# A change to a kernel

A Trainium2 kernel in raw Bass. Each change is traced through the code before it is run; then its result is given, and at the end why.

## The inputs

From the reference program:

~~~python
kernel_name = 'mk_gnn_resnorm_d1_gnn_r32_ce6c53'
~~~

The reference program's inputs, by name, type and shape:

~~~text
x: float32 [3125, 128]
src: int32 [53125]
dst: int32 [53125]
edge_attr_64: float32 [53125, 64]
L0_gnn_u: float32 [1, 4]
L0_gnn_W1: float32 [192, 128]
L0_gnn_b1: float32 [128]
L0_gnn_g1: float32 [128]
L0_gnn_be1: float32 [128]
L0_gnn_W2: float32 [256, 256]
L0_gnn_b2: float32 [256]
L0_gnn_g2: float32 [256]
L0_gnn_be2: float32 [256]
L0_gnn_Wl: float32 [256, 128]
L0_gnn_bl: float32 [128]
~~~

## The kernel

This version passes the check below. Parts that the changes do not touch are left out, as marked.

~~~python
from contextlib import ExitStack
import concourse.bass as bass
from concourse import mybir
F32 = mybir.dt.float32
BF16 = mybir.dt.bfloat16
I32 = mybir.dt.int32
ALU = mybir.AluOpType
ACT = mybir.ActivationFunctionType
AX_X = mybir.AxisListType.X
P = 128
EPS = 1e-5
TINY = 1e-20
TILES = 4
GROUP = TILES * P
U = 4
KEEP = 3
WIN = 64
# ... lines 18 to 36 stand in the diff
    assert NAGG >= N + WIN and NI % 2 == 0
    CH = 4 * PN
    CHUNKS = [(c, min(CH, N - c)) for c in range(0, N, CH)]
    NC = len(CHUNKS)
    DVE_MEAN = 2
    DVE_RELU = 4
    BATCH = [(t, min(4, NT - t)) for t in range(0, NT, 4)]
# ... lines 44 to 50 stand in the diff
    ctx = ExitStack()
    with ctx:
        def sb(name, shape, dt=F32):
            return ctx.enter_context(nc.sbuf_tensor(name, shape, dt))
        def pb(name, shape):
            return ctx.enter_context(nc.psum_tensor(name, shape, F32))
        def sem(name):
            return ctx.enter_context(nc.semaphore(name))
        GF = TILES * F
        res = sb("res", [P, NI * KEEP * GF])
        work = sb("work", [P, 6, GF])
        away = work[:, 0, :]
        sq = work[:, 4:6, :]
# ... lines 64 to 71 stand in the diff
        agg = sb("agg", [P, NAGG])
        cnt = sb("cnt", [P, NAGG])
        srci = sb("srci", [P, TILES, NG], I32)
        loc = sb("loc", [P, TILES, NG])
        basei = sb("basei", [1, NG], I32)
        ident = sb("ident", [P, P])
        w1x = sb("w1x", [P, F])
        w1e = sb("w1e", [P, 2, F])
        iota = sb("iota", [P, WIN])
        ones = sb("ones", [P, 1])
        onesb = sb("onesb", [P, P], BF16)
        epsc = sb("epsc", [P, 1])
        col = sb("col", [P, 24])
        cntc = sb("cntc", [P, NT])
        rowc = sb("rowc", [1, 4])
        rowi = sb("rowi", [1, 4], I32)
# ... lines 88 to 94 stand in the diff
        wsum = srci[:, :, :].rearrange("p j g -> p (j g)").bitcast(F32)[:, 0:U * WIN].rearrange(
            "p (q w) -> p q w", q=U)
        giota = hotb[:, :, :].rearrange("p q w -> p (q w)").bitcast(F32)
        at = NI * KEEP * GF
        def tail(n):
            nonlocal at
# ... lines 101 to 111 stand in the diff
        sgn = tail(F)
        gbc = tail(F)
        near = 0
# ... lines 115 to 118 left out
        h2 = head(H2 * N)
        xn = head(NT * F)
        w2 = head(H2 * P)
        wl = head(H2 * F)
        blr = head(F)
        zo = head(NT * F)
        h2r = head(H2 * N)
        z = head(NT * F)
# ... lines 127 to 129 left out
        bs3 = head(NT * 6)
        mv3 = head(NT * 2)
        rs3 = head(NT)
        nm3 = head(NT)
# ... lines 134 to 145 stand in the diff
        psS = pb("psS", [P, 512])
        psX = pb("psX", [P, 512])
        psA = [psH[0], psH[1], psC[0], psC[1]]
        negu = psX[:, 0:F].unsqueeze(1).broadcast_to([P, TILES, F])
        BANK = [psT[0], psT[1], psS] + psA
# ... lines 151 to 158 stand in the diff
        s_wsgn = sem("w1_signed")
        s_dv = sem("dve_chain")
# ... lines 161 to 180 stand in the diff
        h_ready = sem("h_ready")
        sq_ready = sem("sq_ready")
        h_summed = sem("h_summed")
# ... lines 184 to 187 left out
        cnt_ps = sem("cnt_psum_ready")
# ... lines 189 to 240 left out
        C_SUM, C_G, C_BE, C_B1, C_M, C_Q, C_V, C_SD, C_R, C_S, C_T, C_U, C_AG, C_NU = range(14)
        k2 = col[:, 14:20]
        def c(i, n=1):
            return col[:, i:i + n]
# ... lines 245 to 252 left out
        def first(i, q, back_by):
            return isinstance(i, int) and U * i + q < back_by
        def normalise(act, b, zv, zov):
            t0, n = BATCH[b]
# ... lines 257 to 260 left out
        def counts_out(q):
            q.dma_start(cntc[0:PN, :], cnt[0:1, 0:N]).then_inc(s_cc, 16)
        def counts_to_dram(q):
            q.wait_ge(s_rc, 2)
            q.dma_start(rc_dram.rearrange("(p t) -> p t", t=NT), cntc[0:PN, :]).then_inc(s_rcd, 16)
# ... lines 266 to 271 left out
        def invert_counts(dve):
# ... lines 273 to 275 left out
            dve.reciprocal(cntc[0:PN, :], cntc[0:PN, :]).then_inc(s_rc, 1)
        def general(dve, resg):
# ... lines 278 to 282 left out
            dve.wait_ge(hot_saved, 16 * NI)
# ... lines 284 to 286 left out
            dve.tensor_tensor(loc[:, :, :], loc[:, :, :],
                              psT[0][:, 0:NG].unsqueeze(1).broadcast_to([P, TILES, NG]), ALU.add).then_inc(g_iota, 1)
            with dve.Fori(0, NI) as i:
                for q in range(U):
# ... lines 291 to 297 left out
                    with dve.Fori(0, NB) as b:
                        dve.wait_ge(g_iota, (NB + 1) * g + b + 2)
                        for j in range(TILES):
                            last = dve.tensor_scalar(ghot[:, j * WIDE:(j + 1) * WIDE], now,
                                                     loc[:, j, bass.ds(g, 1)], None, ALU.is_equal)
                        last.then_inc(g_hot, 1)
                        dve.wait_ge(g_hot, NB * g + b + 1)
                        dve.tensor_scalar(now, now, float(WIDE), None, ALU.add).then_inc(g_iota, 1)
                        dve.wait_ge(g_summed, NB * g + b + 1)
                        a = agg[:, bass.ds(b * WIDE, WIDE)]
                        n = cnt[:, bass.ds(b * WIDE, WIDE)]
                        dve.tensor_tensor(a, a, psH[0][:, 0:WIDE], ALU.add)
                        dve.tensor_tensor(n, n, psH[1][:, 0:WIDE], ALU.add).then_inc(g_added, 1)
                        dve.wait_ge(g_added, NB * g + b + 1)
            none = res[:, NI * KEEP * GF - NAGG:NI * KEEP * GF]
# ... lines 313 to 315 left out
            dve.tensor_scalar(none, none, c(C_U), -1.0, ALU.mult, ALU.mult).then_inc(g_added, 1)
            dve.wait_ge(g_added, NB * NG + 2)
            dve.tensor_tensor(agg[:, :], agg[:, :], none, ALU.add)
            invert_counts(dve)
            dve.drain().then_inc(sums_over, 1)
# ... lines 321 to 332 stand in the diff
            sp.dma_start(w2x, W2[0:F, :]).then_inc(s_cols, 16)
            for k, v in ((C_G, g1), (C_BE, be1), (C_B1, b1)):
                sp.dma_start(c(k), v.rearrange("(p a) -> p a", a=1)).then_inc(s_cols, 16)
# ... lines 336 to 348 stand in the diff
            done = 0
            for part in YSAVES:
                t, n = part[0][0], sum(w for _, w in part)
                done += len(part)
# ... lines 353 to 384 stand in the diff
            wide = sp.value_load(rowi[0:1, 0:1], min_val=0, max_val=N)
            def load_hot(i, par):
                sp.dma_start((hotb, hotb2)[par][:, :, :].rearrange("p q w -> p (q w)"),
                             hot_dram[bass.ds(i, 1), :, :].rearrange("a p w -> (a p) w")
                             ).then_inc(hot_back[par], 16)
            def load_back(i):
# ... lines 391 to 394 left out
                sp.dma_start(resg(i, 0), spill[bass.ds(i + 1, 1), :, :].rearrange("a p f -> (a p) f")
                             ).then_inc(reload, 16)
            h2v = h2.rearrange("p (h t c) -> p h t c", h=H2, t=NT)
            xnv2 = xn[0:PN, :].rearrange("p (t f) -> p t f", t=NT)
# ... lines 399 to 405 stand in the diff
                        sp.dma_start(xnv2[a:b, bass.ds(k * XTP, XTP), :],
                                     x[bass.ds(k * XTP * PN, XTP * PN), :].rearrange("(t p) f -> p t f", p=PN)[a:b]
                                     ).then_inc(s_nodein, 16)
# ... lines 409 to 415 stand in the diff
                                 x[RCN * XTP * PN:N, :].rearrange("(t p) f -> p t f", p=PN)[a:b]).then_inc(s_nodein, 16)
            def load_weights():
                sp.dma_start(w2, W2[F:2 * F, :]).then_inc(s_nodein, 16)
                sp.dma_start(wl.rearrange("p (k c) -> p k c", k=H2), Wl.rearrange("(k p) c -> p k c", k=H2)
                             ).then_inc(s_nodein, 16)
                sp.dma_start(blr[0:PN, :], bl.partition_broadcast(PN)).then_inc(s_nodein, 16)
            with sp.If(wide < WIN):
# ... lines 423 to 446 left out
            with sp.Else():
# ... lines 448 to 458 left out
                with sp.Fori(0, RCN) as k:
# ... lines 460 to 464 left out
            zov = zo[0:PN, :].rearrange("p (t f) -> p t f", t=NT)
            for b, (t, n) in enumerate(BATCH):
                sp.wait_ge(s_zo, t + n)
                for c0, c1 in CUTS:
                    sp.dma_start(ov[c0:c1, t:t + n, :], zov[c0:c1, t:t + n, :]).then_inc(s_out, 16)
# ... lines 470 to 477 stand in the diff
                               pattern=[[-1, P]], channel_multiplier=1).then_inc(s_ident, 1)
            pool.memset(zeros, 0.0).then_inc(s_zr, 1)
            pool.iota(iota[:, :], [[1, WIN]], base=0, channel_multiplier=0,
                      allow_small_or_imprecise_dtypes=True)
            pool.memset(onesb[:, :], 1.0)
            pool.memset(ones[:, :], 1.0)
            pool.memset(epsc[:, :], EPS)
            pool.drain().then_inc(s_set, 1)
            def gather_x(q):
                rows = slot(0, q)
# ... lines 488 to 494 stand in the diff
                if i >= 2:
                    pool.wait_ge(h_ready, g - U + 1)
                if q == KEEP and i:
# ... lines 498 to 512 stand in the diff
            pool.wait_ge(s_idx, 1)
            for i in range(NI):
                for q in range(EARLY if i == 0 else 0, U):
                    gather(i, q)
            def add_window(i, q):
                g = U * i + q
                base = nc.values_load(basei[0:1, bass.ds(g, 1)], engines=(mybir.EngineType.Pool,), min_val=0,
                                      max_val=N, skip_runtime_bounds_check_because="dst holds node numbers")
                pool.wait_ge(wsum_ready, g + 1)
                if not first(i, q, 1):
                    pool.wait_ge(agg_added, g)
                w = agg[:, bass.ds(base, WIN)]
                pool.tensor_tensor(w, w, wsum[:, q, :], ALU.add).then_inc(agg_added, 1)
            wide = pool.value_load(rowi[0:1, 0:1], min_val=0, max_val=N)
            pool.wait_ge(agg_set, 2)
            pool.wait_ge(u_negated, 1)
            pool.tensor_scalar(agg[:, :], agg[:, :], c(C_NU), None, ALU.mult).then_inc(agg_set, 1)
            pool.wait_ge(agg_set, 3)
            with pool.If(wide < WIN):
# ... lines 532 to 534 left out
                with pool.Fori(1, NI // 2) as k:
# ... lines 536 to 542 left out
            for c0, cw in CHUNKS[DVE_MEAN:]:
                pool.tensor_tensor(agg[:, c0:c0 + cw], agg[:, c0:c0 + cw], cnt[:, c0:c0 + cw], ALU.mult
                                   ).then_inc(s_meanp, 1)
# ... lines 546 to 580 stand in the diff
                    last = pe.matmul(psH[b % 2][0:PN, t * F:(t + 1) * F], xtv[:, t0 + t, :], w1x[:, :],
                                     start=True, stop=True)
                last.then_inc(s_yps, 1)
            pe.wait_ge(s_idx, 1)
            pe.wait_ge(s_set, 1)
# ... lines 586 to 612 stand in the diff
                        pe.wait_ge(xg_copied, q - 1)
                    for j in range(TILES):
                        last = pe.transpose(psC[q % 2][:, j * P:(j + 1) * P], slot(0, q)[:, j * F:(j + 1) * F],
# ... lines 616 to 626 stand in the diff
                    for j in range(TILES):
                        last = pe.matmul(psH[q % 2][:, j * F:(j + 1) * F], xgt[q % 2][:, j * P:(j + 1) * P], w1x[:, :],
# ... lines 629 to 646 stand in the diff
                counts(i)
            turn_first(0)
            for q in range(U):
                if q < U - 1:
# ... lines 651 to 659 stand in the diff
            last.then_inc(s_folded, 1)
            pe.wait_ge(s_uin, 1)
            pe.matmul(psX[:, 0:F], work[:, 3, F:2 * F], work[:, 3, 0:F], start=True, stop=True).then_inc(s_ups, 1)
            wide = pe.value_load(rowi[0:1, 0:1], min_val=0, max_val=N)
            def window_sum(i, q):
# ... lines 665 to 667 left out
                if not first(i, q, 4):
                    pe.wait_ge(wsum_ready, g - 3)
                for j in range(TILES):
                    n = min(WIN + BEYOND, (TILES - j) * WIN)
                    last = pe.matmul(psA[q][:, 0:n], mx[:, q, j * F:(j + 1) * F], hotf[:, q, j * WIN:j * WIN + n],
                                     start=(j == 0), stop=(j == TILES - 1))
                last.then_inc(summed, 1)
# ... lines 675 to 681 left out
            with pe.Else():
# ... lines 683 to 685 left out
                with pe.Fori(0, NG) as g:
                    with pe.Fori(0, NB) as b:
# ... lines 688 to 692 left out
                        for j in range(TILES):
                            last = pe.matmul(psH[1][:, 0:WIDE], work[:, 3, F:2 * F],
                                             ghot[:, j * WIDE:(j + 1) * WIDE], start=(j == 0), stop=(j == TILES - 1))
                        last.then_inc(g_summed, 1)
            pe.wait_ge(s_w2s, 1)
            for h in range(H2):
                last = pe.matmul(psX[:, 2 * F + h:2 * F + h + 1], w2[:, h * P:(h + 1) * P], c(C_U), start=True,
                                 stop=True)
            last.then_inc(s_w2s, 1)
# ... lines 702 to 720 left out
            assert len(BATCH) <= len(BANK)
            for b, (t0, n) in enumerate(BATCH):
                pe.wait_ge(s_h2r, b + 1 if b < DVE_RELU else H2 * (b + 1) - DVE_RELU)
                pe.wait_ge(s_h2rd, min(b + 1, DVE_RELU))
                for t in range(n):
                    o = BANK[b][0:PN, t * F:(t + 1) * F]
                    for h in range(H2):
                        n0 = h * N + (t0 + t) * PN
                        last = pe.matmul(o, h2r[:, n0:n0 + PN], wl[:, h * F:(h + 1) * F], start=False,
                                         stop=(t == n - 1 and h == H2 - 1))
                last.then_inc(s_ops, 1)
                if 1 <= b < len(BATCH) - 3:
# ... lines 733 to 757 stand in the diff
                    act.wait_ge(prod_ready, q - 1)
                act.activation(xgt[q % 2], psC[q % 2][:, :], ACT.Copy).then_inc(xg_copied, 1)
            def squares(i, q):
                g = U * i + q
                act.wait_ge(h_ready, g + 1)
                if q == KEEP:
                    act.dma_start(spill[bass.ds(i, 1), :, :].rearrange("a p f -> (a p) f"), away).then_inc(spilled, 16)
                elif q == KEEP - 1:
                    act.wait_ge(hotb_ready, U * i + U)
                    act.dma_start(hot_dram[bass.ds(i, 1), :, :].rearrange("a p w -> (a p) w"),
                                  hotb[:, :, :].rearrange("p q w -> p (q w)")).then_inc(hot_saved, 16)
# ... lines 769 to 804 stand in the diff
            act.wait_ge(s_bn1, 4)
            act.activation(c(C_SD), c(C_V), ACT.Sqrt).then_inc(s_sqrt1, 1)
            mark_edgeless(1)
            wide = act.value_load(rowi[0:1, 0:1], min_val=0, max_val=N)
            def hot_rows(i, q, par, uses):
# ... lines 810 to 812 left out
                if not first(i, q, 4):
                    act.wait_ge(summed, g - 3)
                act.activation(hotf[:, q, :], (hotb, hotb2)[par][:, q, :], ACT.Copy).then_inc(hotf_ready, 1)
            def window_out(i, q):
                g = U * i + q
                act.wait_ge(summed, g + 1)
                if not first(i, q, 4):
                    act.wait_ge(agg_added, g - 3)
                act.activation(wsum[:, q, :], psA[q][:, 0:WIN], ACT.Copy).then_inc(wsum_ready, 1)
# ... lines 822 to 828 left out
            act.wait_ge(prod_ready, NG)
# ... lines 830 to 837 left out
            for n, (c0, cw) in enumerate(CHUNKS):
                act.wait_ge(s_h2, H2 * (n + 1))
# ... lines 840 to 859 left out
            for b, (t0, n) in enumerate(BATCH):
                act.wait_ge(s_rag, b + 1)
                act.activation(rs3[0:PN, t0:t0 + n], m3[:, t0:t0 + n, 1], ACT.Sqrt, bias=epsc[0:PN, :]
# ... lines 863 to 865 left out
            normalise(act, len(BATCH) - 1, zv, zov)
        @block.vector
        def _(dve):
            chain = [0]
            def link(ins):
                chain[0] += 1
                ins.then_inc(s_dv, 1)
                dve.wait_ge(s_dv, chain[0])
            dve.memset(w1e[:, :, :], 0.0).then_inc(s_w, 1)
            dve.memset(cnt[:, :], 0.0)
            dve.wait_ge(s_w1x, 32)
# ... lines 877 to 909 stand in the diff
            dve.memset(col[:, C_M:C_M + 1], 0.0).then_inc(s_idx, 1)
            def onehot_b(i, q):
                g = U * i + q
                if q == 0 and not (isinstance(i, int) and i == 0):
                    dve.wait_ge(cnt_ps, i)
                    dve.wait_ge(hot_saved, 16 * i)
                dve.tensor_tensor(hotb[:, q, :].rearrange("p (j w) -> p j w", j=TILES),
                                  iota[:, :].unsqueeze(1).broadcast_to([P, TILES, WIN]),
                                  loc[:, :, bass.ds(g, 1)].broadcast_to([P, TILES, WIN]), ALU.is_equal).then_inc(hotb_ready, 1)
# ... lines 919 to 926 stand in the diff
                        dve.wait_ge(cnt_added, g)
                    w = cnt[:, bass.ds(bases[q], WIN)]
                    dve.tensor_tensor(w, w, psC[0][:, q * WIN:(q + 1) * WIN], ALU.add).then_inc(cnt_added, 1)
            def make_h(i, q):
                g = U * i + q
                dve.wait_ge(prod_ready, g + 1)
                if isinstance(i, int) and i == 0 and q < EARLY:
                    dve.tensor_copy(slot(i, q), psH[q % 2][:, :]).then_inc(h_ready, 1)
                    return
                dve.wait_ge(gathered[q], 64 * i if q < EARLY else 64 * (i + 1))
                dve.tensor_tensor(slot(i, q), psH[q % 2][:, :], slot(i, q), ALU.add).then_inc(h_ready, 1)
            def sum_h(i, q):
                g = U * i + q
                dve.wait_ge(h_ready, g + 1)
                if not first(i, q, 1):
                    dve.wait_ge(h_summed, g)
                dve.tensor_tensor(psS[:, :], slot(i, q), psS[:, :], ALU.add).then_inc(h_summed, 1)
            def sum_sq(i, q):
# ... lines 945 to 948 left out
                dve.tensor_tensor(psX[:, :], sq[:, q % 2, :], psX[:, :], ALU.add).then_inc(sq_summed, 1)
# ... lines 950 to 952 left out
            def edge_step(i):
                for q in range(U):
                    if isinstance(i, int) and U * i + q == NG - 1:
                        add_counts(i)
                    make_h(i, q)
                    if q < U - 1:
                        onehot_b(i, q + 1)
                    elif not (isinstance(i, int) and i == NI - 1):
                        onehot_b(i + 1, 0)
                    sum_h(i, q)
                    if q == 1 and not (isinstance(i, int) and i == 0):
                        add_counts(i - 1)
                    if isinstance(i, int) and U * i + q == NG - 1:
                        dve.wait_ge(h_summed, NG)
                        dve.wait_ge(sq_summed, NG - 1)
                        fold(0, psS)
# ... lines 969 to 984 stand in the diff
            edge_step(NI - 1)
            dve.wait_ge(sq_summed, NG)
            fold(1, psX)
# ... lines 988 to 993 left out
            bn(dve.tensor_scalar(c(C_M, 2), psT[0][:, 0:2], 1.0 / E, None, ALU.mult))
            bn(dve.tensor_tensor(c(C_V), c(C_M), c(C_M), ALU.mult))
            bn(dve.tensor_tensor(c(C_V), c(C_Q), c(C_V), ALU.subtract))
            bn(dve.tensor_scalar(c(C_V), c(C_V), 0.0, EPS, ALU.max, ALU.add))
            bn(dve.tensor_tensor(c(C_M), c(C_M), c(C_B1), ALU.add))
            bn(dve.tensor_tensor(c(C_M), c(C_B1), c(C_M), ALU.subtract))
# ... lines 1000 to 1002 left out
            dve.wait_ge(spilled, 16 * NI)
            dve.tensor_scalar(work[:, 3, 0:F], ident[:, :], c(C_U), -1.0, ALU.mult, ALU.mult)
            dve.memset(work[:, 3, F:2 * F], 1.0).then_inc(s_uin, 1)
            dve.tensor_scalar(c(C_NU), c(C_U), -1.0, None, ALU.mult).then_inc(u_negated, 1)
# ... lines 1007 to 1032 left out
            dve.tensor_scalar(w2, w2, c(C_S), None, ALU.mult).then_inc(s_w2s, 1)
# ... lines 1034 to 1039 left out
            for n, (c0, cw) in enumerate(CHUNKS):
                for h in range(H2):
# ... lines 1042 to 1044 left out
                    dve.tensor_tensor(hc, BANK[k % len(BANK)][:, 0:cw], hc, ALU.add).then_inc(s_h2, 1)
                dve.wait_ge(s_h2, H2 * n + 1)
# ... lines 1047 to 1068 left out
            for h in range(H2):
                last = dve.scalar_tensor_tensor(out=colh[:, 12 + h:13 + h], in0=colh[:, 14 + h:15 + h],
# ... lines 1071 to 1073 left out
            dve.wait_ge(s_h2, NC * H2)
            for k in range(DVE_RELU + 1):
                for part, n in ((0, k), (1, k - 1)):
# ... lines 1077 to 1083 left out
                    else:
                        dve.wait_ge(s_h2n, n + 1)
                        dve.tensor_scalar(h2r[:, N + c0:N + c0 + cw], hc, 0.0, None, ALU.max).then_inc(s_h2rd, 1)
# ... lines 1087 to 1089 left out
            def out_relu(b):
                t0, n = BATCH[b]
                dve.wait_ge(s_ops, b + 1)
                dve.scalar_tensor_tensor(out=z[0:PN, t0 * F:(t0 + n) * F], in0=BANK[b][0:PN, 0:n * F], scalar=0.0,
                                         in1=xn[0:PN, t0 * F:(t0 + n) * F], op0=ALU.max, op1=ALU.add).then_inc(s_z, 1)
            def row_stats(b):
                t0, n = BATCH[b]
# ... lines 1097 to 1100 left out
            def join_stats(b):
                t0, n = BATCH[b]
# ... lines 1103 to 1106 left out
            def rstd(b):
                t0, n = BATCH[b]
                dve.wait_ge(s_sqrt3, b + 1)
                dve.reciprocal(rs3[0:PN, t0:t0 + n], rs3[0:PN, t0:t0 + n]).then_inc(s_rs, 1)
            def shift(b):
                t0, n = BATCH[b]
                dve.wait_ge(s_rs, b + 1)
                dve.scalar_tensor_tensor(out=nm3[0:PN, t0:t0 + n], in0=m3[:, t0:t0 + n, 0], scalar=-1.0,
                                         in1=rs3[0:PN, t0:t0 + n], op0=ALU.mult, op1=ALU.mult).then_inc(s_ln, 1)
            NBT = len(BATCH)
# ... lines 1117 to 1123 left out
_INS = ['x', 'src', 'dst', 'edge_attr_64', 'L0_gnn_W1', 'L0_gnn_b1', 'L0_gnn_g1', 'L0_gnn_be1', 'L0_gnn_W2',
        'L0_gnn_b2', 'L0_gnn_g2', 'L0_gnn_be2', 'L0_gnn_Wl', 'L0_gnn_bl']
def kernel(**inputs):
    import numpy as np
    import concourse.bacc as bacc
# ... lines 1129 to 1140 stand in the diff
~~~

## The check

Each version is built for the chip and then run in the instruction-level simulator with its race detector on. The run must end, and the outputs must be finite and agree with the reference within bounds. A version can fail by a data race, a semaphore race, a deadlock, NaN or inf, wrong values, a read of memory that it has not written, or a refusal by the build. The simulator fills memory that was never written with NaN and refuses most reads of bytes that still belong to an earlier tile.

## Change 1, to the kernel above

~~~diff
--- before.py
+++ after.py
@@ -18,19 +18,15 @@
 BEYOND = 64
 WIDE = 256
 EARLY = 3
-def gnn_kernel(nc, x, src, dst, ea, W1, b1, g1, be1, W2, b2, g2, be2, Wl, bl, out):
+def gnn_kernel(nc, E, x, xt, src, dst, dst_rows, ea, W1, b1, g1, be1, W2, b2, g2, be2, Wl, bl, out):
     N, F = x.shape
-    E, FE = ea.shape
+    NG, FE = ea.shape[0], ea.shape[1] // 2
     H2 = W2.shape[1] // P
     NT = 25
     PN = N // NT
-    NG = (E + GROUP - 1) // GROUP
     NI = NG // U
     assert F == P and FE * 2 == P and NT * PN == N and NG == NI * U and H2 == 2
-    LAST = E - (NG - 1) * GROUP
-    LP = LAST // TILES
-    LR = LAST - LP * TILES
-    PAD = N
+    assert (NG - 1) * GROUP < E <= NG * GROUP
     YROWS = 25 * P
     NB = (N + WIDE) // WIDE
     NAGG = NB * WIDE
@@ -44,7 +40,7 @@
     XLOADS = [BATCH[0:1], BATCH[1:2], BATCH[2:4], BATCH[4:]]
     YSAVES = [BATCH[0:2], BATCH[2:4], BATCH[4:6], BATCH[6:]]
     ytab = nc.dram_tensor("ytab", (YROWS, F), F32, kind="Internal").ap()
-    h2x_dram = nc.dram_tensor("h2x_dram", (NT, P, H2 * PN), F32, kind="Internal").ap()
+    h2x_dram = nc.dram_tensor("h2x_dram", (P, H2, N), F32, kind="Internal").ap()
     spill = nc.dram_tensor("spill", (NI, P, TILES * F), F32, kind="Internal").ap()
     rc_dram = nc.dram_tensor("rc_dram", (N,), F32, kind="Internal").ap()
     hot_dram = nc.dram_tensor("hot_dram", (NI, P, U * TILES * WIN), BF16, kind="Internal").ap()
@@ -64,8 +60,7 @@
         mx = work[:, 0:4, :]
         back = work[:, 4, :]
         work2 = sb("work2", [P, 4, TILES * WIN])
-        ear = work2[:, 0:2, :]
-        eat = work2[:, 2:4, :]
+        eat = work2
         hotf = work2
         hotb = sb("hotb", [P, U, TILES * WIN], BF16)
         hotb2 = work[:, 5, :].bitcast(BF16).rearrange("p (q w) -> p q w", q=U)
@@ -88,7 +83,6 @@
         RCN = NI // 2 - 5
         XTP = NT // RCN
         CUTS = [(0, PN // 16 * 16), (PN // 16 * 16, PN)]
-        ROWS = [(0, (NG - 1) // 16 * 16), ((NG - 1) // 16 * 16, NG - 1)]
         NODEIN = 16 * ((H2 + len(CUTS)) * (RCN + 1) + 3 + 3 * H2)
         TAB = 16 * (len(CUTS) * len(YSAVES) + 1)
         ghot = work2[:, :, :].rearrange("p q w -> p (q w)")
@@ -101,11 +95,10 @@
             at -= n
             return res[:, at:at + n]
         xt0 = tail(N)
-        xn0 = tail(NT * F)
         ysb = tail(NT * F)
-        srow = tail(GROUP)
+        dsti = tail(TILES * NG)
         drow = tail(GROUP)
-        srowf = tail(GROUP)
+        drowb = tail(P)
         drowf = tail(GROUP)
         rowst = tail(4)
         zeros = tail(F)
@@ -134,12 +127,14 @@
         colh = head(16)
         mv2 = head(2 * H2)
         assert H2 * N + NT * F + (H2 + H2 + 1) * P <= 9 * KEEP * GF and near <= (NI - 3) * KEEP * GF
+        XP = 20
+        XW = XP * NT
+        XN = PN // XP
+        XLAST = (PN - XN * XP) * NT
         w2x = agg[:, 0:H2 * P]
-        h2x = agg[:, H2 * P:H2 * P + H2 * PN]
-        assert H2 * P + H2 * PN <= GF
+        h2x = agg[:, 3 * GF:3 * GF + H2 * XW]
         xgt = [agg[:, (1 + k) * GF:(2 + k) * GF] for k in range(2)]
-        srci0 = agg[:, 3 * GF:3 * GF + EARLY * TILES].bitcast(I32).rearrange("p (g j) -> p g j", g=EARLY)
-        assert NT == NI - 1 and all((i + 1) * KEEP * GF <= NI * KEEP * GF - N + i * PN for i in range(NT))
+        assert XW <= 512 and XLAST and XN + 1 <= (NI * KEEP * GF - N) // (KEEP * GF) - 1
         psT = [pb(f"psT{i}", [P, 512]) for i in range(2)]
         psH = [pb(f"psH{i}", [P, GF]) for i in range(2)]
         psC = [pb(f"psC{i}", [P, GF]) for i in range(2)]
@@ -151,8 +146,8 @@
         s_x = [sem(f"x_loaded{k}") for k in range(len(XLOADS))]
         s_w1x = sem("w1x_loaded")
         s_w = sem("w_loaded")
-        s_rowset = sem("rows_preset")
-        s_rows = sem("rows_loaded")
+        s_rows = sem("dst_loaded")
+        s_src = sem("src_loaded")
         s_cols = sem("cols_loaded")
         s_ident = sem("ident_ready")
         s_pool = sem("pool_chain")
@@ -161,20 +156,16 @@
         s_rowf = sem("rows_as_float")
         s_rowt = sem("rows_turned")
         s_idx = sem("indices_ready")
-        s_xps = sem("x_turned_psum")
-        s_xt = sem("xt_ready")
         s_yps = sem("y_psum")
         s_ysb = sem("y_ready")
         s_zr = sem("zeros_ready")
         s_tab = sem("table_written")
+        x_ps = sem("w2_x_psum")
         x_out = sem("w2_x_copied")
         x_saved = sem("w2_x_saved")
-        ea_loaded = [sem(f"ea_loaded{i}") for i in range(2)]
-        ea_turned = sem("ea_turned")
-        eat_ready = sem("eat_ready")
+        ea_loaded = [sem(f"ea_loaded{i}") for i in range(U)]
         prod_ready = sem("ea_product_ready")
         gathered = [sem(f"gathered{i}") for i in range(U)]
-        s_src0 = sem("first_sources_loaded")
         x_gathered = [sem(f"x_rows_gathered{i}") for i in range(EARLY)]
         xg_turned = sem("x_rows_turned")
         xg_copied = sem("x_rows_copied")
@@ -321,12 +312,10 @@
         block = ctx.enter_context(nc.Block())
         @block.sync
         def _(sp):
-            xv = x.rearrange("(p t) f -> p t f", t=NT)
-            xnv = xn0[0:PN, :].rearrange("p (t f) -> p t f", t=NT)
             for k, part in enumerate(XLOADS):
                 t, n = part[0][0], sum(w for _, w in part)
-                for a, b in CUTS:
-                    sp.dma_start(xnv[a:b, t:t + n, :], xv[a:b, t:t + n, :]).then_inc(s_x[k], 16)
+                sp.dma_start(xt0[:, t * PN:(t + n) * PN].rearrange("f (t p) -> f t p", t=n), xt[:, t:t + n, :]
+                             ).then_inc(s_x[k], 16)
             sp.wait_ge(s_w, 1)
             sp.dma_start(w1e[0:FE, 0, :], W1[F:F + FE, :]).then_inc(s_cols, 16)
             sp.dma_start(w1e[FE:P, 1, :], W1[F:F + FE, :]).then_inc(s_cols, 16)
@@ -336,13 +325,11 @@
             sp.wait_ge(s_zr, 1)
             sp.dma_start(ytab[N:YROWS, :], zeros[0:YROWS - N, :]).then_inc(s_tab, 16)
             def load_ea(i, q):
-                if not first(i, q, 2):
-                    sp.wait_ge(ea_turned, U * i + q - 1)
-                s = ea_loaded[q % 2]
-                sp.dma_start(ear[:, q % 2, :],
-                             ea[bass.ds((i * U + q) * GROUP, GROUP), :].rearrange(
-                                 "(p j) f -> p (j f)", j=TILES)).then_inc(s, 16)
-            for q in range(2):
+                if not first(i, q, U):
+                    sp.wait_ge(prod_ready, U * i + q - U + 1)
+                sp.dma_start(eat[:, q, :], ea[bass.ds(i * U + q, 1), :, :].rearrange("g p e -> (g p) e")
+                             ).then_inc(ea_loaded[q], 16)
+            for q in range(U):
                 load_ea(0, q)
             yv = ytab[0:N, :].rearrange("(p t) f -> p t f", t=NT)
             ysv = ysb[0:PN, :].rearrange("p (t f) -> p t f", t=NT)
@@ -353,32 +340,13 @@
                 sp.wait_ge(s_ysb, done)
                 for a, b in CUTS:
                     sp.dma_start(yv[a:b, t:t + n, :], ysv[a:b, t:t + n, :]).then_inc(s_tab, 16)
-            for q in range(2, U):
-                load_ea(0, q)
             for k, v in enumerate((g2, be2, b2)):
                 for h in range(H2):
                     sp.dma_start(k2[:, 2 * k + h:2 * k + h + 1],
                                  v[h * P:(h + 1) * P].rearrange("(p a) -> p a", a=1)).then_inc(s_nodein, 16)
-            with sp.Fori(1, NI - 1) as i:
+            with sp.Fori(1, NI) as i:
                 for q in range(U):
                     load_ea(i, q)
-            for q in range(U - 1):
-                load_ea(NI - 1, q)
-            sp.wait_ge(ea_turned, NG - 2)
-            sp.wait_ge(s_tab, TAB)
-            e0 = (NG - 1) * GROUP
-            s = ea_loaded[1]
-            sp.dma_start(ear[0:LP, 1, :],
-                         ea[e0:e0 + LP * TILES, :].rearrange("(p j) f -> p (j f)", j=TILES)).then_inc(s, 16)
-            sp.dma_start(ear[LP:LP + 1, 1, 0:LR * FE],
-                         ea[e0 + LP * TILES:E, :].rearrange("(p j) f -> p (j f)", p=1)).then_inc(s, 16)
-            zr = ytab[N:YROWS, :].rearrange("r f -> (r f)")
-            n1 = (TILES - LR) * FE
-            sp.dma_start(ear[LP:LP + 1, 1, LR * FE:],
-                         zr[0:n1].rearrange("(p f) -> p f", p=1)).then_inc(s, 16)
-            n2 = (P - LP - 1) * TILES * FE
-            sp.dma_start(ear[LP + 1:P, 1, :],
-                         zr[n1:n1 + n2].rearrange("(p f) -> p f", f=TILES * FE)).then_inc(s, 16)
             sp.wait_ge(spilled, 16 * NI)
             sp.wait_ge(hot_saved, 16 * NI)
             sp.wait_ge(s_folded, 3)
@@ -399,7 +367,7 @@
             def load_nodes(k, half):
                 for h in range(H2 if half == 0 else 0):
                     sp.dma_start(h2v[:, h, bass.ds(k * XTP, XTP), :],
-                                 h2x_dram[bass.ds(k * XTP, XTP), :, h * PN:(h + 1) * PN].rearrange("t p c -> p t c")
+                                 h2x_dram[:, h, bass.ds(k * XTP * PN, XTP * PN)].rearrange("p (t c) -> p t c", c=PN)
                                  ).then_inc(s_nodein, 16)
                 if half == 1:
                     for a, b in CUTS:
@@ -409,7 +377,7 @@
             def load_rest():
                 for h in range(H2):
                     sp.dma_start(h2v[:, h, RCN * XTP:NT, :],
-                                 h2x_dram[RCN * XTP:NT, :, h * PN:(h + 1) * PN].rearrange("t p c -> p t c")
+                                 h2x_dram[:, h, RCN * XTP * PN:N].rearrange("p (t c) -> p t c", c=PN)
                                  ).then_inc(s_nodein, 16)
                 for a, b in CUTS:
                     sp.dma_start(xnv2[a:b, RCN * XTP:NT, :],
@@ -470,8 +438,6 @@
             sp.wait_ge(s_out, 16 * len(CUTS) * len(BATCH))
         @block.gpsimd
         def _(pool):
-            pool.memset(srow.bitcast(I32), PAD)
-            pool.memset(drow.bitcast(I32), PAD).then_inc(s_rowset, 1)
             pool.memset(ident[:, :], 0.0).then_inc(s_pool, 1)
             pool.wait_ge(s_pool, 1)
             pool.affine_select(out=ident[:, :], in_=ident[:, :], compare_op=ALU.not_equal, fill=1.0, base=0,
@@ -488,7 +454,7 @@
                 for j in range(TILES):
                     pool.indirect_dma_start(
                         rows[:, j * F:(j + 1) * F], None, x,
-                        bass.IndirectOffsetOnAxis(ap=srci0[:, q, j:j + 1], axis=0)
+                        bass.IndirectOffsetOnAxis(ap=srci[:, j, q:q + 1], axis=0)
                     ).then_inc(x_gathered[q], 16)
             def gather(i, q):
                 g = U * i + q
@@ -498,15 +464,15 @@
                     pool.wait_ge(spilled, 16 * i)
                     pool.wait_ge(sq_ready, g - U + 1)
                     pool.wait_ge(h_summed, g - U + 1)
-                if i == NI - 1 and q == 0:
-                    pool.wait_ge(cnt_ps, NT)
+                if (i + 1) * KEEP * GF > NI * KEEP * GF - N and q == 0:
+                    pool.wait_ge(x_ps, XN + 1)
                 rows = res[:, (i * KEEP + q) * GF:(i * KEEP + q + 1) * GF] if q < KEEP else away
                 for j in range(TILES):
                     pool.indirect_dma_start(
                         rows[:, j * F:(j + 1) * F], None, ytab,
                         bass.IndirectOffsetOnAxis(ap=srci[:, j, g:g + 1], axis=0)
                     ).then_inc(gathered[q], 16)
-            pool.wait_ge(s_src0, 16)
+            pool.wait_ge(s_src, 16)
             for q in range(EARLY):
                 gather_x(q)
             pool.wait_ge(s_tab, TAB)
@@ -546,35 +512,18 @@
         @block.tensor
         def _(pe):
             pe.wait_ge(s_ident, 1)
-            def turn_lists():
+            def spread_bases():
                 pe.wait_ge(s_rowf, 2)
-                for k, r in enumerate((srowf, drowf)):
-                    rv = r[0:NG, :].rearrange("g (p j) -> g j p", j=TILES)
-                    for j in range(TILES):
-                        last = pe.transpose((psS, psX)[k][:, j * NG:(j + 1) * NG], rv[:, j, :], ident[0:NG, 0:NG])
-                    last.then_inc(s_rowt, 1)
-                pe.transpose(psT[0][0:1, 0:NG], rowst[0:NG, 0:1], ident[0:NG, 0:NG])
+                pe.matmul(psT[0][:, 0:NG], drowb[0:NG, :], ident[0:NG, 0:NG], start=True, stop=True)
                 pe.transpose(psT[1][0:1, 0:NG], rowst[0:NG, 2:3], ident[0:NG, 0:NG]).then_inc(s_rowt, 1)
-            xv = xn0[0:PN, :].rearrange("p (t f) -> p t f", t=NT)
-            xtv = xt0.rearrange("f (p t) -> f t p", t=NT)
-            def turn_x(b):
-                t0, n = BATCH[b]
-                pe.wait_ge(s_x[next(k for k, part in enumerate(XLOADS) if BATCH[b] in part)], 16 * len(CUTS))
-                if b >= 2:
-                    pe.wait_ge(s_xt, b - 1)
-                for t in range(n):
-                    last = pe.transpose(psC[b % 2][:, t * PN:(t + 1) * PN], xv[:, t0 + t, :], ident[0:PN, 0:PN])
-                last.then_inc(s_xps, 1)
+            xtv = xt0.rearrange("f (t p) -> f t p", t=NT)
             LISTS = len(BATCH) - 1
-            turn_x(0)
             for b, (t0, n) in enumerate(BATCH):
-                if b + 1 < len(BATCH):
-                    turn_x(b + 1)
-                pe.wait_ge(s_xt, b + 1)
+                pe.wait_ge(s_x[next(k for k, part in enumerate(XLOADS) if BATCH[b] in part)], 16)
                 if b == 0:
                     pe.wait_ge(s_wsgn, 1)
                 if b == LISTS:
-                    turn_lists()
+                    spread_bases()
                 if b >= 2:
                     pe.wait_ge(s_ysb, b - 1)
                 for t in range(n):
@@ -586,27 +535,14 @@
             pe.wait_ge(s_wsgn, 2)
             def product(i, q):
                 g = U * i + q
-                pe.wait_ge(ea_loaded[q % 2], 16 * (2 * i + q // 2 + 1) if not (isinstance(i, int) and g == NG - 1)
-                           else 16 * (2 * i + q // 2 + 4))
-                if not first(i, q, 2):
-                    pe.wait_ge(eat_ready, g - 1)
-                for b in range(2):
-                    last = pe.transpose(psT[q % 2][:, b * P:(b + 1) * P], ear[:, q % 2, b * P:(b + 1) * P], ident[:, :])
-                last.then_inc(ea_turned, 1)
-                pe.wait_ge(eat_ready, g + 1)
+                pe.wait_ge(ea_loaded[q], 16 * (i + 1))
                 if not first(i, q, 2):
                     pe.wait_ge(h_ready, g - 1)
                 for b in range(2):
-                    last = pe.matmul(psH[q % 2][:, b * 2 * F:(b + 1) * 2 * F], eat[:, q % 2, b * P:(b + 1) * P],
+                    last = pe.matmul(psH[q % 2][:, b * 2 * F:(b + 1) * 2 * F], eat[:, q, b * P:(b + 1) * P],
                                      w1e[:, :, :].rearrange("p a f -> p (a f)"), start=True, stop=True)
                 last.then_inc(prod_ready, 1)
             def turn_first(q):
-                pe.wait_ge(ea_loaded[q % 2], 16 * (q // 2 + 1))
-                if q >= 2:
-                    pe.wait_ge(eat_ready, q - 1)
-                for b in range(2):
-                    last = pe.transpose(psT[q % 2][:, b * P:(b + 1) * P], ear[:, q % 2, b * P:(b + 1) * P], ident[:, :])
-                last.then_inc(ea_turned, 1)
                 if q < EARLY:
                     pe.wait_ge(x_gathered[q], 64)
                     if q >= 2:
@@ -616,11 +552,13 @@
                                             ident[:, :])
                     last.then_inc(xg_turned, 1)
             def product_first(q):
-                pe.wait_ge(eat_ready, q + 1)
+                pe.wait_ge(ea_loaded[q], 16)
+                if q == 0:
+                    pe.wait_ge(s_ysb, len(BATCH))
                 if q >= 2:
                     pe.wait_ge(h_ready, q - 1)
                 for b in range(2):
-                    last = pe.matmul(psH[q % 2][:, b * 2 * F:(b + 1) * 2 * F], eat[:, q % 2, b * P:(b + 1) * P],
+                    last = pe.matmul(psH[q % 2][:, b * 2 * F:(b + 1) * 2 * F], eat[:, q, b * P:(b + 1) * P],
                                      w1e[:, :, :].rearrange("p a f -> p (a f)"), start=(b == 0), stop=(q >= EARLY and b == 1))
                 if q < EARLY:
                     pe.wait_ge(xg_copied, q + 1)
@@ -629,18 +567,20 @@
                                          start=False, stop=(j == TILES - 1))
                 last.then_inc(prod_ready, 1)
             def counts(i):
-                turned_out = not (isinstance(i, int) and i == NI - 1)
                 pe.wait_ge(hotb_ready, U * (i + 1))
                 if not (isinstance(i, int) and i == 0):
                     pe.wait_ge(cnt_added, U * i)
-                for q in range(U):
-                    for j in range(TILES):
-                        last = pe.matmul(psC[0][:, q * WIN:(q + 1) * WIN], onesb[:, :], hotb[:, q, j * WIN:(j + 1) * WIN],
-                                  start=(j == 0), stop=(j == TILES - 1))
-                for h in range(H2 if turned_out else 0):
-                    last = pe.matmul(psC[0][:, U * WIN + h * PN:U * WIN + (h + 1) * PN], w2x[:, h * P:(h + 1) * P],
-                              xt0[:, bass.ds(i * PN, PN)], start=True, stop=True)
+                for j in range(TILES):
+                    last = pe.matmul(psC[0][:, 0:U * WIN].rearrange("p (q w) -> p q w", q=U), onesb[:, :],
+                                     hotb[:, :, j * WIN:(j + 1) * WIN], start=(j == 0), stop=(j == TILES - 1))
                 last.then_inc(cnt_ps, 1)
+            def x_product(k, n):
+                if not (isinstance(k, int) and k == 0):
+                    pe.wait_ge(x_out, H2 * k)
+                for h in range(H2):
+                    last = pe.matmul(psT[h][:, 0:n * NT].rearrange("o (p t) -> o p t", t=NT), w2x[:, h * P:(h + 1) * P],
+                                     xtv[:, :, bass.ds(k * XP, n)].rearrange("f t p -> f p t"), start=True, stop=True)
+                last.then_inc(x_ps, 1)
             def edge_step(i):
                 for q in range(U):
                     product(i, q)
@@ -651,9 +591,12 @@
                     turn_first(q + 1)
                 product_first(q)
             counts(0)
-            with pe.Fori(1, NI - 1) as i:
+            with pe.Fori(1, XN + 1) as i:
+                x_product(i - 1, XP)
                 edge_step(i)
-            edge_step(NI - 1)
+            x_product(XN, PN - XN * XP)
+            with pe.Fori(XN + 1, NI) as i:
+                edge_step(i)
             for k in range(2):
                 pe.wait_ge(s_folded, k + 1)
                 last = pe.matmul(psT[0][:, k:k + 1], sq_fold(k), ones[:, :], start=True, stop=True)
@@ -733,25 +676,14 @@
                     bias(b + 3)
         @block.scalar
         def _(act):
-            act.dma_start(srci0, src[0:EARLY * GROUP].rearrange("(g p j) -> p g j", p=P, j=TILES)).then_inc(s_src0, 16)
             act.dma_start(w1x[:, :], W1[0:F, :]).then_inc(s_w1x, 16)
             act.dma_start(gbc, g1.partition_broadcast(P)).then_inc(s_w1x, 16)
-            act.wait_ge(s_rowset, 1)
-            for r, d in ((srow, src), (drow, dst)):
-                for a, b in ROWS:
-                    act.dma_start(r[a:b, :].bitcast(I32),
-                                  d[a * GROUP:b * GROUP].rearrange("(g e) -> g e", e=GROUP)).then_inc(s_rows, 16)
-                act.dma_start(r[NG - 1:NG, 0:LAST].bitcast(I32),
-                              d[(NG - 1) * GROUP:E].rearrange("(g e) -> g e", g=1)).then_inc(s_rows, 16)
+            act.dma_start(srci[:, :, :], src).then_inc(s_src, 16)
+            act.dma_start(drow[0:NG, :].bitcast(I32), dst_rows).then_inc(s_rows, 16)
+            act.dma_start(dsti.bitcast(I32).rearrange("p (j g) -> p j g", j=TILES), dst).then_inc(s_rows, 16)
             for b, (t, n) in enumerate(BATCH):
                 act.wait_ge(s_yps, b + 1)
                 act.activation(ysb[0:PN, t * F:(t + n) * F], psH[b % 2][0:PN, 0:n * F], ACT.Copy).then_inc(s_ysb, 1)
-            def turned(i, q):
-                g = U * i + q
-                act.wait_ge(ea_turned, g + 1)
-                if not first(i, q, 2):
-                    act.wait_ge(prod_ready, g - 1)
-                act.activation(eat[:, q % 2, :], psT[q % 2][:, 0:2 * P], ACT.Copy).then_inc(eat_ready, 1)
             def x_rows_out(q):
                 act.wait_ge(xg_turned, q + 1)
                 if q >= 2:
@@ -769,36 +701,33 @@
                 if not first(i, q, 2):
                     act.wait_ge(sq_summed, g - 1)
                 act.activation(sq[:, q % 2, :], slot(i, q), ACT.Square).then_inc(sq_ready, 1)
-            def x_product_out(i):
-                act.wait_ge(cnt_ps, i + 1)
-                if not (isinstance(i, int) and i == 0):
-                    act.wait_ge(x_saved, 16 * i)
-                act.activation(h2x, psC[0][:, U * WIN:U * WIN + H2 * PN], ACT.Copy).then_inc(x_out, 1)
-                act.wait_ge(x_out, i + 1)
-                act.dma_start(h2x_dram[bass.ds(i, 1), :, :].rearrange("a p c -> (a p) c"), h2x).then_inc(x_saved, 16)
+            def x_product_out(k, n):
+                act.wait_ge(x_ps, k + 1)
+                if not (isinstance(k, int) and k == 0):
+                    act.wait_ge(x_saved, 16 * k)
+                for h in range(H2):
+                    act.activation(h2x[:, h * XW:h * XW + n * NT], psT[h][:, 0:n * NT], ACT.Copy).then_inc(x_out, 1)
+                act.wait_ge(x_out, H2 * (k + 1))
+                act.dma_start(h2x_dram[:, :, bass.ds(k * XW, n * NT)],
+                              h2x.rearrange("p (h c) -> p h c", h=H2)[:, :, 0:n * NT]).then_inc(x_saved, 16)
             def edge_step(i):
                 for q in range(U):
-                    if q < U - 1:
-                        turned(i, q + 1)
-                        if isinstance(i, int) and i == 0 and q + 1 < EARLY:
-                            x_rows_out(q + 1)
-                    elif not (isinstance(i, int) and i == NI - 1):
-                        turned(i + 1, 0)
-                    if q == 0 and not (isinstance(i, int) and i == 0):
-                        x_product_out(i - 1)
+                    if isinstance(i, int) and i == 0 and q + 1 < EARLY:
+                        x_rows_out(q + 1)
                     squares(i, q)
-            act.wait_ge(s_idx, 1)
-            turned(0, 0)
             x_rows_out(0)
             edge_step(0)
             act.wait_ge(s_tab, TAB)
-            with act.Fori(1, NI - 1) as i:
+            with act.Fori(1, XN + 1) as i:
+                x_product_out(i - 1, XP)
                 edge_step(i)
-            edge_step(NI - 1)
+            x_product_out(XN, PN - XN * XP)
+            with act.Fori(XN + 1, NI) as i:
+                edge_step(i)
             def mark_edgeless(half):
                 if half == 0:
                     act.wait_ge(cnt_added, NG)
-                    act.wait_ge(x_saved, 16 * NT)
+                    act.wait_ge(x_saved, 16 * (XN + 1))
                 cut = slice(half * NAGG // 2, (half + 1) * NAGG // 2)
                 act.activation(agg[:, cut], cnt[:, cut], ACT.Relu, bias=ones[:, :], scale=-1.0).then_inc(agg_set, 1)
             mark_edgeless(0)
@@ -877,33 +806,29 @@
             link(dve.tensor_scalar(sgn, gbc, 0.0, 2.0, ALU.is_ge, ALU.mult))
             link(dve.tensor_scalar(sgn, sgn, -1.0, None, ALU.add))
             dve.tensor_tensor(w1x[:, :], w1x[:, :], sgn, ALU.mult).then_inc(s_wsgn, 1)
-            xtv = xt0.rearrange("f (p t) -> f t p", t=NT)
-            def turned_x(b):
-                t0, n = BATCH[b]
-                dve.wait_ge(s_xps, b + 1)
-                dve.tensor_copy(xtv[:, t0:t0 + n, :], psC[b % 2][:, 0:n * PN].rearrange("f (t p) -> f t p", t=n)
-                                ).then_inc(s_xt, 1)
-            turned_x(0)
-            turned_x(1)
-            dve.wait_ge(s_rows, 96)
-            dve.tensor_copy(srowf[0:NG, :], srow[0:NG, :].bitcast(I32))
+            dve.wait_ge(s_rows, 32)
             link(dve.tensor_copy(drowf[0:NG, :], drow[0:NG, :].bitcast(I32)))
-            turned_x(2)
+            dve.tensor_copy(loc[:, :, :].rearrange("p j g -> p (j g)"), dsti.bitcast(I32))
             dve.tensor_reduce(rowst[0:NG, 0:1], drowf[0:NG, :], AX_X, ALU.min)
-            turned_x(3)
             link(dve.tensor_reduce(rowst[0:NG, 1:2], drowf[0:NG, :], AX_X, ALU.max))
-            turned_x(4)
-            dve.tensor_scalar(drowf[0:NG, :], drowf[0:NG, :], rowst[0:NG, 0:1], None, ALU.subtract).then_inc(s_rowf, 1)
+            dve.tensor_copy(drowb[0:NG, :], rowst[0:NG, 0:1].broadcast_to([NG, P])).then_inc(s_rowf, 1)
             dve.tensor_tensor(rowst[0:NG, 2:3], rowst[0:NG, 1:2], rowst[0:NG, 0:1], ALU.subtract).then_inc(s_rowf, 1)
-            for b in range(5, len(BATCH)):
-                turned_x(b)
-            dve.wait_ge(s_rowt, 3)
-            link(dve.tensor_copy(srci[:, :, :].rearrange("p j g -> p (j g)"), psS[:, 0:TILES * NG]))
             dve.wait_ge(s_cols, 16 * 6)
             for a in range(2):
                 last = dve.tensor_tensor(w1e[:, a, :], w1e[:, a, :], sgn, ALU.mult)
             last.then_inc(s_wsgn, 1)
-            dve.tensor_copy(loc[:, :, :].rearrange("p j g -> p (j g)"), psX[:, 0:TILES * NG])
+            link(dve.tensor_scalar(c(C_AG), c(C_G), 0.0, 2.0, ALU.is_ge, ALU.mult))
+            link(dve.tensor_scalar(c(C_AG), c(C_AG), -1.0, None, ALU.add))
+            link(dve.tensor_tensor(c(C_B1), c(C_B1), c(C_AG), ALU.mult))
+            link(dve.tensor_tensor(c(C_AG), c(C_G), c(C_AG), ALU.mult))
+            link(dve.tensor_scalar(c(C_AG), c(C_AG), TINY, None, ALU.max))
+            link(dve.reciprocal(c(C_T), c(C_AG)))
+            link(dve.tensor_tensor(c(C_T), c(C_T), c(C_BE), ALU.mult))
+            dve.memset(psS[:, :], 0.0)
+            dve.memset(psX[:, :], 0.0)
+            dve.wait_ge(s_rowt, 1)
+            link(dve.tensor_tensor(loc[:, :, :], loc[:, :, :], psT[0][:, 0:NG].unsqueeze(1).broadcast_to([P, TILES, NG]),
+                                   ALU.subtract))
             link(dve.tensor_reduce(rowc[0:1, 0:1], psT[1][0:1, 0:NG], AX_X, ALU.max))
             dve.tensor_copy(rowi[0:1, 0:1], rowc[0:1, 0:1])
             link(dve.tensor_copy(basei[0:1, :], psT[0][0:1, 0:NG]))
@@ -919,8 +844,6 @@
             def add_counts(i):
                 bases = [dve.value_load(basei[0:1, bass.ds(U * i + q, 1)], min_val=0, max_val=N) for q in range(U)]
                 dve.wait_ge(cnt_ps, i + 1)
-                if not (isinstance(i, int) and i == NI - 1):
-                    dve.wait_ge(x_out, i + 1)
                 for q in range(U):
                     g = U * i + q
                     if not first(i, q, 1):
@@ -969,16 +892,7 @@
                     sum_sq(i, q)
             dve.wait_ge(s_set, 1)
             dve.wait_ge(s_idx, 1)
-            link(dve.tensor_scalar(c(C_AG), c(C_G), 0.0, 2.0, ALU.is_ge, ALU.mult))
-            link(dve.tensor_scalar(c(C_AG), c(C_AG), -1.0, None, ALU.add))
-            link(dve.tensor_tensor(c(C_B1), c(C_B1), c(C_AG), ALU.mult))
-            link(dve.tensor_tensor(c(C_AG), c(C_G), c(C_AG), ALU.mult))
-            link(dve.tensor_scalar(c(C_AG), c(C_AG), TINY, None, ALU.max))
-            link(dve.reciprocal(c(C_T), c(C_AG)))
-            link(dve.tensor_tensor(c(C_T), c(C_T), c(C_BE), ALU.mult))
             onehot_b(0, 0)
-            dve.memset(psS[:, :], 0.0)
-            dve.memset(psX[:, :], 0.0)
             edge_step(0)
             with dve.Fori(1, NI - 1) as i:
                 edge_step(i)
@@ -1129,12 +1043,30 @@
     from concourse.bass_utils import run_bass_kernel_spmd as run
     nc = bacc.Bacc("TRN2", target_bir_lowering=False, num_devices=1)
     arrays, args = {}, []
-    for name in _INS:
-        a = np.ascontiguousarray(inputs[name])
+    given = {name: np.asarray(inputs[name]) for name in _INS}
+    x, src, dst, ea = (given[name] for name in _INS[:4])
+    N, F = x.shape
+    E, FE = ea.shape
+    NT = 25
+    NG = -(-E // GROUP)
+    def whole_groups(a, fill):
+        return np.concatenate([a, np.full((NG * GROUP - E,) + a.shape[1:], fill, a.dtype)])
+    src, dst, ea = whole_groups(src, N), whole_groups(dst, N), whole_groups(ea, 0)
+    laid = {
+        'x': x,
+        'x_turned': x.reshape(N // NT, NT, F).transpose(2, 1, 0),
+        'src': src.reshape(NG, P, TILES).transpose(1, 2, 0),
+        'dst': dst.reshape(NG, P, TILES).transpose(1, 2, 0),
+        'dst_rows': dst.reshape(NG, GROUP),
+        'edge_attr': ea.reshape(NG, P, 2, 2, FE).transpose(0, 3, 4, 2, 1).reshape(NG, 2 * FE, 2 * P),
+    }
+    laid.update((name, given[name]) for name in _INS[4:])
+    for name, a in laid.items():
+        a = np.ascontiguousarray(a)
         arrays[f"in_{name}"] = a
         args.append(nc.dram_tensor(f"in_{name}", a.shape, mybir.dt.from_np(a.dtype), kind="ExternalInput").ap())
     shape = inputs['x'].shape
     args.append(nc.dram_tensor("out_dram", shape, F32, kind="ExternalOutput").ap())
-    gnn_kernel(nc, *args)
+    gnn_kernel(nc, E, *args)
     r = run(nc, [arrays], core_ids=[0])
     return r.results[0]["out_dram"]
~~~

### Trace

1. Hunks in diff order.
   - Signature: `E`, `xt`, `dst_rows` added; NG and FE now come from `ea.shape`; `LAST`, `LP`, `LR`, `PAD` go.
   - `h2x_dram` becomes (P, H2, N). `eat` is all of `work2`; `ear` and `ROWS` go.
   - Tail of `res`: `xn0`, `srow`, `srowf` go; `dsti`, `drowb` come.
   - `XP`, `XW`, `XN`, `XLAST`; `h2x` moves to `agg[:, 3*GF:...]`; `srci0` goes.
   - Semaphores: `x_ps`, `s_src` and four `ea_loaded` come; `s_rowset`, `s_xps`, `s_xt`, `ea_turned`, `eat_ready`, `s_src0` go.
   - SP: x loads turned, ea loads per slot, `load_nodes` and `load_rest` sources.
   - Pool: presets removed, `srci` offsets, `x_ps` wait.
   - PE: `spread_bases`, no `turn_x` or ea transposes, `counts` in four matmuls, `x_product` in psT, loops split at XN+1.
   - ACT: index loads, `x_product_out` split, `turned` gone.
   - DVE: index preparation, constants and psS/psX memsets moved, `x_out` wait gone.
   - Host: padding and layouts.

2. Sizes. The old assert NT == NI - 1 gives NI = 26, NG = 104. PN = N // NT is 125 for x [3125, 128]. YROWS = 3200 must exceed N, and PN = 125, N = 3125 is consistent. XW = 500, XN = 6, XLAST = 125. The second limit is (39936 - 3125)//1536 - 1 = 22, and 7 fits. A PN divisible by 20 would trip the `XLAST` assert; PN = 125 is not, and the remainder branch is written for a nonzero remainder. NAGG = 13*256 = 3328; `h2x` spans 1536..2536, inside `agg` and clear of `xgt` at 512..1536 and `w2x` at 0..256.

3. Host layouts. `x.reshape(PN, NT, F).transpose(2,1,0)` is (F, NT, PN), node = p*NT + t. `xt0` now holds t*PN + p; `xtv[:, t0+t, :]` is [F, PN], and ysb saves with "(p t) f". These agree. For ea, edge j = 2b + a maps to partition a*64+f, column b*128+p. The old transpose of `ear[:, b*P:(b+1)*P]` gave the same. Argument order matches: `laid` puts x, x_turned, src, dst, dst_rows, edge_attr before W1. Source padding N reads the zero row of ytab; the x gathers use only groups 0..2, which are real edges.

4. Does the ea stream overwrite a slot still being read? `load_ea(i,q)` waits `prod_ready >= U*i+q-U+1`. For g=4 that is 1, meaning product 0 has ended; for g=57 it is 54; for g=103 it is 100. Product g waits `ea_loaded[q] >= 16*(i+1)`, at the last trip 416 = 26 loads of that slot. Only one load per semaphore is in flight, so the Trainium skill's DMA warning about two in-flight DMAs sharing a semaphore does not bite. ACT waits `prod_ready, NG` before the window phase reuses work2.

5. First products on psH. Batches 0..6 alternate psH[0] and psH[1], ending on psH[0]. `product_first(0)` waits `s_ysb, len(BATCH)` = 7, so ACT has read every batch. Products 2 and 3 wait `h_ready` 1 and 2. This replaces the removed eat_ready ordering.

6. Index lists. `s_rows` receives two DMAs, 32, as waited. `drowf` is linked before the reductions; the min is followed by a linked max before `drowb` reads it. PE waits `s_rowf, 2`. out[m,n] = sum over k of drowb[k,m]*ident[k,n] = base[n] on all 128 partitions, with 104 columns. Row 0 gives `basei`, and psT[1] gives the widths. `s_rowt` is raised once, on the later transpose; the skill's TensorE page says matmuls complete in program order, so 1 covers both. `loc` is copied from dsti, followed by several linked DVE operations, then reduced by psT[0]: one PSUM input, which is legal.

7. Could this prologue stall? PE batches 0..5 need s_x, s_wsgn 1 and s_ysb. ACT issues the index DMAs before its y copies and waits on nothing of DVE there. DVE reaches s_rowf 2 before waiting s_rowt. SP's `s_w` wait is met at DVE's first memset. `s_cols` still gets 6 DMAs, 96, ahead of the moved `C_G`, `C_B1`, `C_BE` arithmetic. It closes without a cycle.

8. psS and psX memsets now precede indices. The old list transposes into those banks are gone, and the printed early PE work writes only psH, psT and psC. Their first readers are later DVE sums.

9. x_product. Output column p*25+t takes xtv[t, k*20+p], so column c is node k*500+c. That lands at `h2x_dram[:, :, k*500...]`; the last product has n=5, 125 columns at 3000..3125. `load_nodes` reads natural columns k*XTP*PN, matching h2v. 500 fp32 columns fit a bank.

10. Its semaphores. PE k waits `x_out >= 2k`: 0, then 2, and 12 for k=6. ACT k waits `x_ps >= k+1`, `x_saved >= 16k`, then `x_out >= 2(k+1)` before its DMA. Two increments per k agree. psT's earlier DVE reads of bases precede `s_idx`, on which PE waits. The later fold into psT[0] follows `s_folded`, reached only through squares ACT issues after its x_out wait. No bank has two engines at once.

11. Is a cycle possible between iterations? At i=1 ACT waits x_ps 1; PE gives it after `counts(0)`, which needs hotb_ready 4. DVE supplies that at q=2 of edge_step(0), needing from ACT only work that ACT has already issued. At i=6, x_product(5) waits x_out 10, raised before ACT's edge_step(5). The final product sits before edge_step(7) on both engines. Loops cover PE 1..6, 7..25 and ACT the same; 0 is unrolled.

12. counts. The four matmuls write [P,4,64] in psC[0], with start only at j=0. PE waits `cnt_added, U*i`. x products no longer share the bank, so DVE needs no x_out wait. For i=0, xg_copied 3 has already freed psC[0].

13. Do gathers overwrite live tail data? xt0 begins at 36811; iteration 23 covers 35328..36864. The condition 24*1536 = 36864 > 36811 holds first at i=23, and Pool waits x_ps 7 there. The other tail parts total 5156 columns, down to 31655, reached by i=20. ysb and zeros are covered by `s_tab, TAB`; dsti, drow, drowb, drowf, rowst, sgn and gbc by `s_idx`.

14. `mark_edgeless` overwrites w2x and h2x after `x_saved, 16*7`, equal to the seven DMAs. Some of the SP waits ahead of its first h2x_dram read are in lines left out; ACT raises agg_set after x_saved. `srci` is loaded once and waited through `s_src` by Pool; wsum reuses it only in the window phase.

15. Weighing: no count or mapping fails. The riskiest new access is the gather over xt0 at i=23, closed by `pool.wait_ge(x_ps, XN + 1)`; next is psT reuse, closed by `pe.wait_ge(x_out, H2 * k)`. What remains is the unprinted consumer waits. The forecast is a pass.

Verdict before the run: it passes the check (chance of passing: 86 in 100).

### Result

The version passed the check.

## Why change 1 passed

A near version failed with a data race:

~~~text
PsumBankConflict: PSUM bank conflict (core 0): PE WRITE(psH0) and the earlier Activation READ(psH0) both use PSUM bank 2, partitions 0-31, and nothing orders them: the earlier instruction is Activation instruction #12 and engine PE is only synchronized with Activation instructions through #10.
Prior Instruction I-2642 : ACT Activation wait:S[y_psum]>=7 out=[dt.float32@res_set+36683:[[39936, 125], [1, 128]]] in=[dt.float32@psH0_set:[[512, 125], [1, 128]], 0, 1, 0] func=ActivationFunctionType.Copy  update:S[y_ready]++1
[cut]
~~~

From that version to this one:

~~~diff
--- before.py
+++ after.py
@@ -554,4 +554,6 @@
             def product_first(q):
                 pe.wait_ge(ea_loaded[q], 16)
+                if q == 0:
+                    pe.wait_ge(s_ysb, len(BATCH))
                 if q >= 2:
                     pe.wait_ge(h_ready, q - 1)
~~~

The tightest place is the handover of `psH[0]` from the y table to the first edge product. With PN = 125 and seven batches, `psH[b % 2]` gives batch 6 to `psH[0]`, and `product_first(0)` writes the same bank. The y loop on PE waits only `pe.wait_ge(s_ysb, b - 1)`, so at b = 6 it knows of five copies.

In the old kernel, `pe.wait_ge(eat_ready, q + 1)` covered the gap, because ACT issues `turned(0, 0)` after all its y copies and its queue is strict FIFO. The change feeds `eat` directly by DMA and removes that wait. `pe.wait_ge(ea_loaded[q], 16)` says nothing about ACT.

The near version lacks the q == 0 wait. The message names ACT's read of `psH0` at `S[y_psum]>=7`, instruction #12, with PE synchronized only through #10. Five DMAs precede the copies on ACT, so #10 is the fifth copy and #12 the seventh. `pe.wait_ge(s_ysb, len(BATCH))` waits for all seven.

The rule is in the Trainium skill's PSUM page and in the message: two engines on one bank and quadrant must be ordered. On a chip the page describes an error and mostly wrong reads when they overlap; whether they would overlap here was not run.

The trace in hindsight. The forecast was right. Step 5 decided it: it placed the last batch in `psH[0]`, found the wait for 7 and named the `eat_ready` ordering it replaces. The message's `[39936, 125]` agrees with step 2 on PN, so XLAST = 125 and its assert holds. Offset 36683 = 33611 + 24 * 128 also agrees with the tail sums of step 13. Step 14 rested partly on left-out SP lines before the first `h2x_dram` read; the pass settles that for the simulator only.

To carry over. When a change removes a copy stage from an engine, check whether waiting on that stage also ordered that engine's earlier reads of a PSUM bank which the next matmul writes. Compare the last count actually waited on with the last user of that bank.
